# A change to a kernel

A Trainium2 kernel in Tile for eight cores. Each change is traced through the code before it is run; then its result is given, and at the end why.

## The inputs

From the reference program:

~~~python
kernel_name = 'mk_metaformer_d1_conv_nhwc512_r4_fe1062'
_drawn_inputs = setup_float32
def setup_float32(seed: int=0):
    np.random.seed(seed)
    _w = jnp.asarray
    def _rec_inputs():
        import jax
        import jax.numpy as jnp
        _gk = jax.random.key(0)
        x = -0.000125 + 0.9999 * jax.random.normal(jax.random.fold_in(_gk, 1), (16, 16, 16, 128), jnp.float32)
        return x
    x = _rec_inputs()
    def _L0_conv_setup():
        import jax, jax.numpy as jnp
        import numpy as np
        B, H, W, C = (16, 16, 16, 128)
        DIM, VDIM = (64, 64)
        key = jax.random.key(0)
        ks = jax.random.split(key, 5)
        s = 0.02
        return {'x': jax.random.normal(ks[0], (B, H, W, C), jnp.float32), 'Wq': jax.random.normal(ks[1], (C, DIM), jnp.float32) * s, 'bq': jnp.zeros((DIM,), jnp.float32), 'Wk': jax.random.normal(ks[2], (C, VDIM), jnp.float32) * s, 'bk': jnp.zeros((VDIM,), jnp.float32), 'Wv': jax.random.normal(ks[3], (C, VDIM), jnp.float32) * s, 'bv': jnp.zeros((VDIM,), jnp.float32), 'Wr': jax.random.normal(ks[4], (DIM, C), jnp.float32) * s, 'br': jnp.zeros((C,), jnp.float32)}
    _L0_conv_all = _L0_conv_setup()
    _L0_conv_in = {k: v for k, v in _L0_conv_all.items() if k in ('Wq', 'bq', 'Wk', 'bk', 'Wv', 'bv', 'Wr', 'br')}
    del _L0_conv_all
    def _L0_ffn_setup():
        import jax, jax.numpy as jnp
        import numpy as np
        NUM_EXPERTS = 8
        TOP_K = 2
        key = jax.random.key(0)
        ks = jax.random.split(key, 6)
        B, S, D, F, E = (2, 512, 128, 384, NUM_EXPERTS)
        scale = 0.02
        return {'x': jax.random.normal(ks[0], (B, S, D), dtype=jnp.float32), 'Wg': jax.random.normal(ks[1], (D, E), dtype=jnp.float32) * scale, 'W1': jax.random.normal(ks[2], (E, D, F), dtype=jnp.float32) * scale, 'W2': jax.random.normal(ks[3], (E, F, D), dtype=jnp.float32) * scale, 'W3': jax.random.normal(ks[4], (E, D, F), dtype=jnp.float32) * scale, 'b3': jax.random.normal(ks[5], (E, F), dtype=jnp.float32) * scale}
    _L0_ffn_all = _L0_ffn_setup()
    _L0_ffn_in = {k: v for k, v in _L0_ffn_all.items() if k in ('Wg', 'W1', 'W2', 'W3', 'b3')}
    del _L0_ffn_all
    return {'x': x, 'L0_conv_Wq': _L0_conv_in['Wq'], 'L0_conv_bq': _L0_conv_in['bq'], 'L0_conv_Wk': _L0_conv_in['Wk'], 'L0_conv_bk': _L0_conv_in['bk'], 'L0_conv_Wv': _L0_conv_in['Wv'], 'L0_conv_bv': _L0_conv_in['bv'], 'L0_conv_Wr': _L0_conv_in['Wr'], 'L0_conv_br': _L0_conv_in['br'], 'L0_ffn_Wg': _L0_ffn_in['Wg'], 'L0_ffn_W1': _L0_ffn_in['W1'], 'L0_ffn_W2': _L0_ffn_in['W2'], 'L0_ffn_W3': _L0_ffn_in['W3'], 'L0_ffn_b3': _L0_ffn_in['b3']}
def setup_float32(seed=0):
    import zlib
    import numpy as np
    out = dict(_drawn_inputs(seed))
    spreads = {'L0_conv_bq': (0.0, 0.8),
     'L0_conv_bk': (0.0, 0.8),
     'L0_conv_bv': (0.0, 0.8),
     'L0_conv_br': (0.0, 0.1)}
    factors = {'L0_conv_Wq': 8.0,
     'L0_conv_Wk': 8.0,
     'L0_conv_Wv': 8.0,
     'L0_conv_Wr': 8.0,
     'L0_ffn_Wg': 8.0,
     'L0_ffn_W1': 7.884,
     'L0_ffn_W2': 7.832,
     'L0_ffn_W3': 7.863,
     'L0_ffn_b3': 8.0}
    for name, (base, spread) in spreads.items():
        noise = np.random.default_rng([zlib.crc32(name.encode()), seed]).standard_normal(out[name].shape)
        drawn = base * np.exp(spread * noise) if base else spread * noise
        out[name] = jnp.asarray(drawn.astype(out[name].dtype))
    for name, factor in factors.items():
        out[name] = (out[name] * factor).astype(out[name].dtype)
    return out
def setup_inputs():
    return {k: jnp.asarray(v).astype(jnp.bfloat16) for k, v in setup_float32(0).items()}
~~~

## The kernel

This version passes the check below.

~~~python
import concourse.bass as bass
import concourse.tile as tile
from concourse import mybir
from concourse.masks import make_identity
BF = mybir.dt.bfloat16
F32 = mybir.dt.float32
ALU = mybir.AluOpType
ACTF = mybir.ActivationFunctionType
AX = mybir.AxisListType
NB = 2
TOK = 256
C = 128
DIM = 64
E = 8
F = 384
NF = 3
GC = 144
SENTINEL = 3.0e38
def input_shard_spec():
    return {"x": (("core_a", "core_b", "hbm"), None, None, None)}
def kernel(tc, ins, outs):
    nc = tc.nc
    out = outs[0]
    with (
        tc.sbuf_pool(name="const", bufs=1) as cp,
        tc.sbuf_pool(name="work", bufs=2) as wp,
        tc.sbuf_pool(name="moe", bufs=8) as mp,
        tc.psum_pool(name="acc", bufs=1) as accp,
        tc.psum_pool(name="hg", bufs=2) as hgp,
        tc.psum_pool(name="scr", bufs=1) as scp,
    ):
        x_sb = [cp.tile([128, 2, C], BF, name=f"x{b}") for b in range(NB)]
        wvk = cp.tile([128, 128], BF, name="wvk")
        wq = cp.tile([128, 128], BF, name="wq")
        rw = cp.tile([128, GC], BF, name="rw")
        wg = cp.tile([128, E], BF, name="wg")
        bq = cp.tile([128, 1], BF, name="bq")
        br = cp.tile([128, 1], BF, name="br")
        w1 = cp.tile([128, E, F], BF, name="w1")
        w3n = cp.tile([E, F], BF, name="w3n")
        w3p = cp.tile([128, E, F], BF, name="w3p")
        w2 = cp.tile([128, E, NF, C], BF, name="w2")
        def load_x(b):
            nc.sync.dma_start(
                out=x_sb[b][:],
                in_=ins["x"][b].rearrange("h w c -> (h w) c").rearrange("(p j) c -> p j c" if b == 0 else "(j p) c -> p j c", j=2),
            )
        def load_w(dst, src, e0):
            nc.sync.dma_start(out=dst[:, e0:e0 + 4], in_=src[e0:e0 + 4].rearrange("e d f -> d e f"))
        def load_w2(e0):
            nc.sync.dma_start(out=w2[:, e0:e0 + 4, :, :],
                              in_=ins["L0_ffn_W2"][e0:e0 + 4].rearrange("e (p j) d -> p e j d", j=NF))
        load_x(0)
        nc.sync.dma_start(out=wq[:, 0:DIM], in_=ins["L0_conv_Wq"][:, :])
        load_x(1)
        nc.sync.dma_start(out=rw[0:DIM, 0:128], in_=ins["L0_conv_Wr"][:, :])
        nc.sync.dma_start(out=wg[:], in_=ins["L0_ffn_Wg"][:, :])
        nc.sync.dma_start(out=wvk[:, 0:64], in_=ins["L0_conv_Wk"][:, :])
        nc.sync.dma_start(out=wvk[:, 64:128], in_=ins["L0_conv_Wv"][:, :])
        nc.sync.dma_start(out=br[:], in_=ins["L0_conv_br"][:].rearrange("(p o) -> p o", o=1))
        load_w(w3p, ins["L0_ffn_W3"], 0)
        def load_rest():
            load_w(w1, ins["L0_ffn_W1"], 4)
            load_w2(0)
            load_w2(4)
        def pair(shape, dt, name):
            return [cp.tile(shape, dt, name=f"{name}_{b}") for b in range(NB)]
        warm = cp.tile([1, 8], F32, name="warm")
        ident = cp.tile([128, 128], BF, name="ident")
        zero = cp.tile([128, 256], BF, name="zero")
        nhalf = cp.tile([128, 2], F32, name="nhalf")
        iw = cp.tile([128, 136], BF, name="iw")
        cent = cp.tile([128, 128], BF, name="cent")
        idh = cp.tile([128, 128], BF, name="idh")
        wglo = cp.tile([128, E], BF, name="wglo")
        wrT = cp.tile([128, 128], BF, name="wrT")
        wqT = cp.tile([128, 128], BF, name="wqT")
        wqr = cp.tile([128, GC], BF, name="wqr")
        acc = [accp.tile([128, 2, 136], F32, name=f"acc{b}") for b in range(NB)]
        st = pair([128, 2, 9], F32, "st")
        mv = pair([128, 2, 2], F32, "mv")
        rs = pair([128, 2], F32, "rs")
        xn = pair([128, 2, C], BF, "xn")
        xnT = pair([128, TOK], BF, "xnT")
        xT = pair([128, TOK], BF, "xT")
        nm = pair([128, 1], F32, "nm")
        ex = pair([128, TOK], BF, "ex")
        sm = pair([128, 1], F32, "sm")
        rv = pair([128, 1], F32, "rv")
        kx = pair([128, 3, 64], BF, "kx")
        xq = pair([128, 2, GC], BF, "xq")
        vm = pair([128, TOK], BF, "vm")
        m_sb = pair([128, GC], BF, "m_sb")
        st2 = pair([128, 2, 9], F32, "st2")
        mv2 = pair([128, 2, 2], F32, "mv2")
        rs2 = pair([128, 2], F32, "rs2")
        xt = pair([128, 2, C], BF, "xt")
        xtT = pair([128, 2, 128], BF, "xtT")
        xt1 = pair([128, 2, 128], BF, "xt1")
        lg = pair([128, 2, 8], F32, "lg")
        m8 = pair([128, 2, 8], F32, "m8")
        half = pair([128, 2], F32, "half")
        rep = pair([128, 2, 8], F32, "rep")
        nb = pair([128, 2], F32, "nb")
        nmr = pair([128, 2], F32, "nmr")
        th = pair([128, 2, 8], F32, "th")
        mask = pair([128, 2, 8], F32, "mask")
        cw = pair([128, 136], BF, "cw")
        cT = pair([8, 2, 128], BF, "cT")
        cb = pair([128, E, 2, 128], BF, "cb")
        xC = pair([128, E, 2, 128], BF, "xC")
        g_last = cp.tile([128, 4, 128], BF, name="g_last")
        P = {}
        small = [nc.vector, nc.gpsimd]
        def scr(b, shape, dt, name):
            return scp.tile(shape, dt, name=name, tag=f"scr{b}")
        def rstd(r, var):
            nc.gpsimd.tensor_tensor(r, var, nhalf[:, 0:r.shape[1]], op=ALU.pow)
        def set_eps(s, eps):
            nc.vector.memset(s[:, :, 6:8], 0.0)
            nc.vector.memset(s[:, :, 8:9], 128.0 * eps)
        def stats(b):
            for j in range(2):
                nc.vector.bn_stats(out=st[b][:, j, 0:6], in_=x_sb[b][:, j, :])
            for j in range(2):
                nc.vector.bn_aggr(out=mv[b][:, j, :], in_=st[b][:, j, :])
        def x_norm(b, j):
            nc.vector.tensor_scalar(
                xn[b][:, j, :], x_sb[b][:, j, :], mv[b][:, j, 0:1], rs[b][:, j:j + 1], op0=ALU.subtract, op1=ALU.mult)
        def x_transpose(b):
            pt = P["pt2", b] = hgp.tile([128, 2, 128], BF, name="pt2", tag="ph")
            for j in range(2):
                nc.tensor.transpose(pt[:, j, :], x_sb[b][:, j, :], ident[:])
        def xT_copy(b):
            nc.scalar.copy(xT[b][:], P["pt2", b][:].rearrange("p j t -> p (j t)"))
        def xn_transpose(b):
            pt = P["pt", b] = scr(b, [128, 2, 128], BF, "pt")
            for j in range(2):
                nc.tensor.transpose(pt[:, j, :], xn[b][:, j, :], ident[:])
        def xnT_copy(b):
            nc.vector.tensor_copy(xnT[b][:], P["pt", b][:].rearrange("p j t -> p (j t)"))
        def kv(b):
            pk = P["pk", b] = scr(b, [128, 512], F32, "pk")
            nc.tensor.matmul(pk[:, 0:TOK], lhsT=wvk[:], rhs=xnT[b][:], start=True, stop=True)
        def kv_max(b):
            nc.vector.tensor_reduce(nm[b][:], P["pk", b][:, 0:TOK], axis=AX.X, op=ALU.max, negate=True)
        def kv_exp(b):
            nc.scalar.activation(out=ex[b][:], in_=P["pk", b][:, 0:TOK], func=ACTF.Exp, bias=nm[b][:], scale=1.0, accum_out=sm[b][:])
        def k_transpose(b):
            pt = P["pt3", b] = scr(b, [128, 2, 128], BF, "pt3")
            for j in range(2):
                nc.tensor.transpose(pt[:, j, :], ex[b][:, j * 128:(j + 1) * 128], ident[:])
        def kx_copy(b):
            nc.vector.tensor_copy(kx[b][:, 0:2, :], P["pt3", b][:, :, 0:64])
        def kv_recip(b):
            nc.vector.reciprocal(rv[b][:], sm[b][:])
        def v_norm(b):
            small[b].tensor_scalar(vm[b][0:64, :], ex[b][64:128, :], rv[b][64:128, :], None, op0=ALU.mult)
        def q_mm(b):
            pq = P["pq", b]
            for j in range(2):
                nc.tensor.matmul(pq[:, j, :], lhsT=xnT[b][:, j * 128:(j + 1) * 128], rhs=wqr[:], start=False, stop=True, skip_group_check=True)
        def q_bias(b):
            pq = P["pq", b] = hgp.tile([128, 2, GC], F32, name="pq", tag="ph")
            nc.tensor.matmul(pq[:], lhsT=bq[:].to_broadcast([128, 128]), rhs=rw[:].unsqueeze(1).to_broadcast([128, 2, GC]),
                             start=True, stop=False, skip_group_check=True)
        def m_mm(b):
            P["pm", b] = scr(b, [128, 512], F32, "pm") if b == 0 else hgp.tile([128, 512], F32, name="pm", tag="ph")
            pm = P["pm", b]
            for j in range(2):
                nc.tensor.matmul(pm[:, 0:GC], lhsT=kx[b][:, j:j + 2, :].rearrange("p j k -> p (j k)"), rhs=xq[b][:, j, :], start=(j == 0), stop=(j == 1))
        def m_scale(b):
            if b == 0:
                nc.vector.tensor_scalar_mul(m_sb[b][:], P["pm", b][:, 0:GC], rv[b][:])
            else:
                nc.scalar.mul(m_sb[b][:], P["pm", b][:, 0:GC], rv[b][:])
        def acc_base(b):
            brb = br[:].to_broadcast([128, 128])
            kw = dict(stop=False, skip_group_check=True)
            nc.tensor.matmul(acc[b][:], lhsT=brb, rhs=iw[:].unsqueeze(1).to_broadcast([128, 2, 136]), start=True, **kw)
            nc.tensor.matmul(acc[b][:, :, 128:136], lhsT=brb, rhs=wglo[:].unsqueeze(1).to_broadcast([128, 2, 8]), start=False, **kw)
            for j in range(2):
                xTj = xT[b][:, j * 128:(j + 1) * 128]
                nc.tensor.matmul(acc[b][:, j, :], lhsT=xTj, rhs=iw[:], start=False, **kw)
                nc.tensor.matmul(acc[b][:, j, 128:136], lhsT=xTj, rhs=wglo[:], start=False, **kw)
        def acc_attn(b):
            for j in range(2):
                vj = vm[b][:, j * 128:(j + 1) * 128]
                nc.tensor.matmul(acc[b][:, j, :], lhsT=vj, rhs=m_sb[b][:, 0:136], start=False, stop=False, skip_group_check=True)
                nc.tensor.matmul(acc[b][:, j, 128:136], lhsT=vj, rhs=m_sb[b][:, 136:144], start=False, stop=True, skip_group_check=True)
        def prep_wg():
            ps = P["g0"] = hgp.tile([128, 512], F32, name="g0", tag="pg")
            nc.tensor.matmul(ps[:, 0:8], lhsT=cent[:], rhs=wg[:], start=True, stop=True)
        def prep_wg_copy():
            nc.vector.tensor_copy(iw[:, 128:136], P["g0"][:, 0:8])
            nc.vector.tensor_sub(wglo[:], P["g0"][:, 0:8], iw[:, 128:136])
        def prep_t():
            ps = hgp.tile([128, 512], BF, name="g2", tag="ph")
            nc.tensor.transpose(ps[:, 0:128], wq[:], ident[:])
            nc.scalar.copy(wqT[:], ps[:, 0:128])
        def prep_rt():
            ps = hgp.tile([128, 512], BF, name="g1", tag="ph")
            nc.tensor.transpose(ps[:, 0:128], rw[:, 0:128], ident[:])
            nc.scalar.copy(wrT[:], ps[:, 0:128])
        def prep_rg():
            ps = hgp.tile([128, 512], F32, name="g3", tag="pg")
            nc.tensor.matmul(ps[:, 0:8], lhsT=wrT[:], rhs=iw[:, 128:136], start=True, stop=False)
            nc.tensor.matmul(ps[:, 0:8], lhsT=wrT[:], rhs=wglo[:], start=False, stop=True)
            P["rg"] = ps
        def prep_rg_copy():
            ps = P["rg"]
            nc.vector.tensor_copy(rw[:, 128:136], ps[:, 0:8])
            nc.vector.tensor_sub(rw[:, 136:144], ps[:, 0:8], rw[:, 128:136])
        def prep_qr():
            ps = P["qr"] = hgp.tile([128, 512], F32, name="g4", tag="ph")
            nc.tensor.matmul(ps[:, 0:GC], lhsT=wqT[:], rhs=rw[:], start=True, stop=True)
        def prep_qr_copy():
            nc.scalar.copy(wqr[:], P["qr"][:, 0:GC])
        w3neg = tc.dram_tile([E * F], BF, name="w3neg")
        def w3_neg():
            nc.scalar.mul(w3n[:], w3n[:], -1.0)
            nc.sync.dma_start(out=w3neg[:].rearrange("(p f) -> p f", p=E), in_=w3n[:])
            load_w(w3p, ins["L0_ffn_W3"], 4)
            load_w(w1, ins["L0_ffn_W1"], 0)
        def w3_fold(e0):
            n = 4 * F
            nc.gpsimd.dma_start(out=w3p[0:127, e0:e0 + 4, :].rearrange("p e f -> p (e f)"),
                                in_=w3neg[e0 * F:e0 * F + n].rearrange("(o f) -> o f", o=1).to_broadcast([127, n]),
                                accum_op=ALU.add)
        def w3_bias():
            nc.sync.dma_start(out=w3p[127:128, :, :], in_=ins["L0_ffn_b3"].rearrange("e f -> (e f)").rearrange("(o e f) -> o e f", o=1, e=E))
        def pe_keep_busy(n, w=256):
            for _ in range(n):
                nc.tensor.matmul(acc[1][:].rearrange("p j c -> p (j c)")[:, 0:w], lhsT=zero[:, 0:128], rhs=zero[:, 0:w], start=True, stop=True)
        def ln_stats(b):
            for j in range(2):
                nc.vector.bn_stats(out=st2[b][:, j, 0:6], in_=acc[b][:, j, 0:128])
        def ln_aggr(b):
            for j in range(2):
                nc.vector.bn_aggr(out=mv2[b][:, j, :], in_=st2[b][:, j, :])
            for j in ((slice(0, 1), slice(1, 2)) if b == 0 else (slice(0, 2),)):
                rstd(rs2[b][:, j], mv2[b][:, j, 1])
        def gate_lg(b):
            (nc.vector.tensor_copy if b == 0 else nc.scalar.copy)(lg[b][:], acc[b][:, :, 128:136])
        def gate_top(b, part):
            if part == 0:
                for j in range(2):
                    nc.vector.max(out=m8[b][:, j, :], in_=lg[b][:, j, :])
            else:
                nc.vector.tensor_add(half[b][:], m8[b][:, :, 0], m8[b][:, :, 1])
                nc.vector.memset(m8[b][:, :, 2:8], SENTINEL)
        def gate_match(b, js=(0, 1)):
            for j in js:
                nc.vector.match_replace(out=rep[b][:, j, :], in_to_replace=m8[b][:, j, :], in_values=lg[b][:, j, :],
                                        imm_value=-SENTINEL)
        def gate_mask(b, j=slice(0, 2)):
            nc.vector.tensor_tensor(mask[b][:, j], rep[b][:, j], lg[b][:, j], op=ALU.not_equal)
        def gate_bias(b, j=slice(0, 2)):
            nc.vector.scalar_tensor_tensor(nb[b][:, j], in0=half[b][:, j], scalar=-0.5, in1=rs2[b][:, j], op0=ALU.mult, op1=ALU.mult)
        def ln_apply(b, j):
            nc.vector.tensor_scalar(xt[b][:, j, :], acc[b][:, j, 0:128], mv2[b][:, j, 0:1], rs2[b][:, j:j + 1],
                                    op0=ALU.subtract, op1=ALU.mult)
        def ln_bias(b):
            nc.vector.scalar_tensor_tensor(nmr[b][:], in0=mv2[b][:, :, 0], scalar=-1.0, in1=rs2[b][:], op0=ALU.mult, op1=ALU.mult)
        def ln_apply_act(b, j):
            nc.scalar.activation(out=xt[b][:, j, :], in_=acc[b][:, j, 0:128], func=ACTF.Identity,
                                 scale=rs2[b][:, j:j + 1], bias=nmr[b][:, j:j + 1])
        def xt_transpose_1():
            pt = P["pt4", 1] = scr(0, [128, 2, 128], BF, "pt4")
            for j in range(2):
                nc.tensor.transpose(pt[:, j, :], xt[1][:, j, :], ident[:])
        def xtT_copy_1():
            nc.vector.tensor_copy(xtT[1][:], P["pt4", 1][:])
            nc.gpsimd.tensor_copy(xt1[1][0:127], xtT[1][0:127])
        def gate_tanh(b, js=(0, 1)):
            for j in js:
                nc.scalar.activation(out=th[b][:, j, :], in_=lg[b][:, j, :], func=ACTF.Tanh,
                                     scale=rs2[b][:, j:j + 1], bias=nb[b][:, j:j + 1])
        def xt_transpose(b, j):
            pt = P["pt4", b, j] = hgp.tile([128, 128], BF, name="pt4", tag="pg")
            nc.tensor.transpose(pt[:], xt[b][:, j, :], ident[:])
        def xtT_copy(b, j):
            nc.vector.tensor_copy(xtT[b][:, j, :], P["pt4", b, j][:])
        def xt1_copy(b, j):
            if j == 0:
                nc.vector.tensor_copy(xt1[b][0:127, j, :], P["pt4", b, j][0:127, :])
            else:
                nc.gpsimd.tensor_copy(xt1[b][0:127, j, :], xtT[b][0:127, j, :])
        def gate_cw(b, j=slice(0, 2)):
            nc.vector.scalar_tensor_tensor(cw[b][:, 0:16].rearrange("p (j e) -> p j e", j=2)[:, j, :], in0=th[b][:, j, :], scalar=1.0,
                                           in1=mask[b][:, j, :], op0=ALU.add, op1=ALU.mult)
        def gate_cwT(b, js=(0, 1)):
            pt = P["pt5", b] = scr(b, [128, 2, 128], BF, "pt5")
            for j in js:
                nc.tensor.transpose(pt[:, j, :], cw[b][:, 8 * j:8 * j + 128], ident[:])
        def gate_cT(b, j=slice(0, 2)):
            nc.scalar.mul(cT[b][:, j, :], P["pt5", b][0:8, j, :], 0.5)
        def bcast_pe(b, j, e0, n, t):
            pb = P["pb", b, j, e0] = scr(t, [128, n, 128], F32, "pb")
            for i in range(n):
                nc.tensor.matmul(pb[:, i, :], lhsT=cw[b][:, 8 * j + e0 + i:8 * j + e0 + i + 1].to_broadcast([128, 128]), rhs=idh[:], start=True, stop=True)
        def xc_dve(b, j, e0, i0, n):
            nc.vector.tensor_mul(xC[b][:, e0 + i0:e0 + i0 + n, j, :], P["pb", b, j, e0][:, i0:i0 + n, :],
                                 xt1[b][:, j:j + 1, :].to_broadcast([128, n, 128]))
        def cb_act(b, j, e0, i0, n):
            nc.scalar.copy(cb[b][:, e0 + i0:e0 + i0 + n, j, :], P["pb", b, j, e0][:, i0:i0 + n, :])
        def xc_pool(b, js, e0, n):
            for e in range(e0, e0 + n):
                nc.gpsimd.tensor_mul(xC[b][:, e, js, :], xt1[b][:, js, :], cb[b][:, e, js, :])
        def bcast_dma(b, j0, e0, e1=E):
            for e in range(e0, e1):
                nc.sync.dma_start(out=cb[b][:, e, j0:, :], in_=cT[b][e:e + 1, j0:, :].unsqueeze(1).to_broadcast([1, 128, 2 - j0, 128]))
        NU = E * NF // 4
        NT = 4 * NU
        acts = {}
        def unit(k):
            t, u = divmod(k, NU)
            return t // 2, t % 2, [divmod(4 * u + i, NF) for i in range(4)], u == NU - 1
        def moe_h(k, act=True):
            if k >= NT:
                return
            b, j, ef, _ = unit(k)
            ph = P["h", k] = hgp.tile([128, 4, 128], F32, name="ph", tag="ph")
            for i, (e, f) in enumerate(ef):
                nc.tensor.matmul(ph[:, i, :], lhsT=w1[:, e, f::NF], rhs=xtT[b][:, j, :], start=True, stop=True)
            if act:
                moe_s(k)
        def moe_s(k):
            s = P["s", k] = mp.tile([128, 4, 128], BF, name="s")
            nc.scalar.activation(out=s[:], in_=P["h", k][:], func=ACTF.Silu)
        def moe_g(k, act=True):
            if k >= NT:
                return
            b, j, ef, _ = unit(k)
            pg = P["g", k] = hgp.tile([128, 4, 128], F32, name="pg", tag="pg") if k < NT - 1 else scr(0, [128, 4, 128], F32, "pg")
            for i, (e, f) in enumerate(ef):
                nc.tensor.matmul(pg[:, i, :], lhsT=w3p[:, e, f::NF], rhs=xC[b][:, e, j, :], start=True, stop=True)
            if act:
                moe_act(k)
        def moe_act(k):
            act = P["act", k] = mp.tile([128, 4, 128], BF, name="act")
            if k < NT - 1:
                nc.vector.tensor_mul(act[:], P["g", k][:], P["s", k][:])
            else:
                for i in (0, 2):
                    nc.scalar.copy(g_last[:, i:i + 2, :], P["g", k][:, i:i + 2, :])
                for i in (0, 2):
                    nc.vector.tensor_mul(act[:, i:i + 2, :], g_last[:, i:i + 2, :], P["s", k][:, i:i + 2, :])
        def moe_o(k):
            if k < 0:
                return
            b, j, ef, last = unit(k)
            act = P["act", k]
            for i, (e, f) in enumerate(ef):
                nc.tensor.matmul(acc[b][:, j, 0:128], lhsT=act[:, i, :], rhs=w2[:, e, f, :],
                                 start=False, stop=(last and i == 3), skip_group_check=True)
        ET = mybir.EngineType
        tok = out.rearrange("b h w c -> (b h w) c").rearrange("(r t) c -> t r c", r=8)
        LO = [0, TOK, TOK + 128, TOK + 192]
        HI = LO[1:] + [2 * TOK]
        dests = [tok[0:TOK].rearrange("(p j) r c -> p r j c", j=2)]
        dests += [tok[LO[i]:HI[i]].rearrange("(q t) r c -> q r t c", t=2) for i in range(1, 4)]
        every = [cp.tile([(HI[i] - LO[i]) // 2, 8, 2, C], BF, name=f"every{i}") for i in range(4)]
        ys = [cp.tile([128, w], BF, name=f"y{i}") for i, w in enumerate((2 * C, C, C))]
        srcs = [ys[0][:], ys[1][:], ys[2][0:64, :], ys[2][64:128, :]]
        with tc.collective(replica_groups=[list(range(8))], shared_outs=[t[:] for t in every], sems=4) as cc:
            def send(i):
                cc.remote_dma_broadcast_einops(every[i][:], srcs[i], remote_sem=cc.sems[i],
                                                repeat="R p (j c) -> S p R j c" if i == 0 else "R (q t) c -> S q R t c",
                                                sizes={"j": 2} if i == 0 else {"t": 2})
            def store(i):
                cc.wait_inc(cc.sems[i], 16, acquire=[every[i][:]])
                (nc.scalar if i == 3 else nc.sync).dma_start(out=dests[i], in_=every[i][:])
            with tc.manual_schedule(engines={ET.PE, ET.Activation, ET.DVE, ET.Pool, ET.SP}):
                nc.vector.memset(warm[:], 0.0)
                nc.scalar.activation(out=warm[:], in_=warm[:], func=ACTF.Exp)
                nc.vector.memset(zero[:], 0.0)
                nc.vector.memset(nhalf[:], -0.5)
                for b in range(NB):
                    set_eps(st[b], 1e-6)
                    set_eps(st2[b], 1e-5)
                nc.vector.memset(wq[:, DIM:128], 0.0)
                nc.vector.memset(rw[DIM:128, 0:128], 0.0)
                nc.vector.memset(bq[DIM:128, :], 0.0)
                for b in range(NB):
                    nc.vector.memset(kx[b][:, 2, :], 0.0)
                    nc.vector.memset(vm[b][DIM:128, :], 0.0)
                    nc.vector.memset(cw[b][:, 16:136], 0.0)
                    nc.vector.memset(xt1[b][:], 1.0)
                make_identity(nc, ident[:])
                nc.gpsimd.dma_start(out=w3n[:], in_=ins["L0_ffn_W3"][:, 127, :])
                nc.gpsimd.dma_start(out=bq[0:DIM, :], in_=ins["L0_conv_bq"][:].rearrange("(p o) -> p o", o=1))
                pe_keep_busy(8)
                stats(0)
                rstd(rs[0][:], mv[0][:, :, 1])
                x_transpose(0)
                xT_copy(0)
                nc.vector.tensor_copy(iw[:, 0:128], ident[:])
                nc.vector.tensor_scalar_mul(idh[:], ident[:], 0.5)
                nc.vector.tensor_scalar_add(cent[:], ident[:], -1.0 / 128.0)
                prep_t()
                pe_keep_busy(3)
                stats(1)
                x_transpose(1)
                prep_rt()
                w3_neg()
                xT_copy(1)
                prep_wg()
                pe_keep_busy(1)
                pe_keep_busy(1, 128)
                x_norm(0, 0)
                x_norm(0, 1)
                rstd(rs[1][:], mv[1][:, :, 1])
                w3_fold(0)
                w3_fold(4)
                w3_bias()
                load_rest()
                prep_wg_copy()
                xn_transpose(0)
                pe_keep_busy(1, 64)
                xnT_copy(0)
                prep_rg()
                prep_rg_copy()
                kv(0)
                pe_keep_busy(1, 128)
                prep_qr()
                pe_keep_busy(2)
                prep_qr_copy()
                q_bias(0)
                kv_max(0)
                kv_exp(0)
                x_norm(1, 0)
                q_mm(0)
                nc.scalar.copy(xq[0][:], P["pq", 0][:])
                x_norm(1, 1)
                xn_transpose(1)
                k_transpose(0)
                acc_base(0)
                nc.scalar.copy(xnT[1][:], P["pt", 1][:].rearrange("p j t -> p (j t)"))
                kx_copy(0)
                kv_recip(0)
                m_mm(0)
                kv(1)
                q_bias(1)
                q_mm(1)
                nc.scalar.copy(xq[1][:], P["pq", 1][:])
                v_norm(0)
                m_scale(0)
                kv_max(1)
                kv_exp(1)
                acc_attn(0)
                pe_keep_busy(4)
                k_transpose(1)
                nc.scalar.activation(out=warm[:], in_=ex[1][0:1, 0:8], func=ACTF.Silu)
                ln_stats(0)
                ln_aggr(0)
                pe_keep_busy(4)
                gate_lg(0)
                gate_top(0, 0)
                nc.vector.tensor_copy(kx[1][:, 0:2, :], P["pt3", 1][:, :, 0:64])
                m_mm(1)
                pe_keep_busy(1)
                acc_base(1)
                gate_top(0, 1)
                kv_recip(1)
                v_norm(1)
                gate_match(0, (0,))
                gate_bias(0, slice(0, 1))
                gate_tanh(0, (0,))
                m_scale(1)
                ln_apply(0, 0)
                gate_match(0, (1,))
                gate_mask(0, slice(0, 1))
                ln_apply(0, 1)
                gate_bias(0, slice(1, 2))
                gate_tanh(0, (1,))
                gate_cw(0, slice(0, 1))
                gate_mask(0, slice(1, 2))
                xt_transpose(0, 0)
                xt_transpose(0, 1)
                xtT_copy(0, 0)
                xt1_copy(0, 0)
                xtT_copy(0, 1)
                gate_cw(0, slice(1, 2))
                bcast_pe(0, 0, 0, 2, 0)
                xc_dve(0, 0, 0, 0, 2)
                moe_h(0)
                bcast_pe(0, 0, 2, 2, 1)
                xc_dve(0, 0, 2, 0, 2)
                xt1_copy(0, 1)
                moe_h(1)
                moe_g(0)
                gate_cwT(0, (1,))
                gate_cT(0, 1)
                bcast_dma(0, 1, 0)
                bcast_pe(0, 0, 4, 4, 1)
                cb_act(0, 0, 4, 0, 2)
                xc_pool(0, 0, 4, 2)
                moe_g(1)
                moe_h(2)
                acc_attn(1)
                moe_h(3)
                cb_act(0, 0, 4, 2, 2)
                xc_pool(0, 0, 6, 2)
                nc.vector.bn_stats(out=st2[1][:, 0, 0:6], in_=acc[1][:, 0, 0:128])
                for k in range(NT):
                    if k < NT - 4:
                        moe_g(k + 2)
                    if k == 6:
                        gate_cwT(1)
                        gate_cT(1)
                        bcast_dma(1, 0, 2)
                        bcast_dma(1, 1, 0, 2)
                    if k == 3 * NU - 1:
                        moe_o(k)
                        nc.scalar.copy(ys[1][:], acc[1][:, 0, 0:128])
                        send(1)
                        moe_h(k + 4)
                        continue
                    moe_h(k + 4)
                    if k == NT - 5:
                        moe_g(k + 3)
                        moe_g(k + 4)
                    moe_o(k)
                    if k == 0:
                        nc.vector.bn_stats(out=st2[1][:, 1, 0:6], in_=acc[1][:, 1, 0:128])
                        ln_aggr(1)
                        gate_lg(1)
                        xc_pool(0, 1, 0, E)
                    elif k == 1:
                        gate_top(1, 0)
                    elif k == 2:
                        gate_top(1, 1)
                        gate_bias(1)
                        gate_match(1)
                        gate_tanh(1, (0,))
                    elif k == 3:
                        gate_mask(1)
                        ln_bias(1)
                        gate_tanh(1, (1,))
                    elif k == 4:
                        gate_cw(1)
                        ln_apply_act(1, 0)
                    elif k == 5:
                        ln_apply(1, 1)
                    elif k == 6:
                        xt_transpose_1()
                        xtT_copy_1()
                        xc_pool(1, 0, 2, 2)
                        xc_pool(1, slice(0, 2), 4, E - 4)
                        xc_pool(1, 1, 0, 4)
                    elif k == 7:
                        bcast_pe(1, 0, 0, 2, 1)
                    elif k == 8:
                        xc_dve(1, 0, 0, 0, 2)
                    if k == 2 * NU - 1:
                        nc.scalar.copy(ys[0][:].rearrange("p (j c) -> p j c", j=2), acc[0][:, :, 0:128])
                        send(0)
                    elif k == NT - 1:
                        nc.vector.tensor_copy(ys[2][:], acc[1][:, 1, 0:128])
                        send(2)
                        send(3)
            for i in range(4):
                store(i)
~~~

## The check

Each version is built for the chip and then run in the instruction-level simulator with its race detector on. The run must end, and the outputs must be finite and agree with the reference within bounds. A version can fail by a data race, a semaphore race, a deadlock, NaN or inf, wrong values, a read of memory that it has not written, or a refusal by the build. The simulator fills memory that was never written with NaN and refuses most reads of bytes that still belong to an earlier tile. Tile gives a tile its slot at its first write; tiles of one tag take their slots in the order in which the code first writes them, while other ready work may be reordered; a deadlock over slots is found when the kernel is built.

## Change 1, to the kernel above

~~~diff
--- before.py
+++ after.py
@@ -37,7 +37,7 @@
         bq = cp.tile([128, 1], BF, name="bq")
         br = cp.tile([128, 1], BF, name="br")
         w1 = cp.tile([128, E, F], BF, name="w1")
-        w3n = cp.tile([E, F], BF, name="w3n")
+        w3n = cp.tile([128, E * F // 128], BF, name="w3n")
         w3p = cp.tile([128, E, F], BF, name="w3p")
         w2 = cp.tile([128, E, NF, C], BF, name="w2")
         def load_x(b):
@@ -57,8 +57,8 @@
         nc.sync.dma_start(out=wg[:], in_=ins["L0_ffn_Wg"][:, :])
         nc.sync.dma_start(out=wvk[:, 0:64], in_=ins["L0_conv_Wk"][:, :])
         nc.sync.dma_start(out=wvk[:, 64:128], in_=ins["L0_conv_Wv"][:, :])
+        load_w(w3p, ins["L0_ffn_W3"], 0)
         nc.sync.dma_start(out=br[:], in_=ins["L0_conv_br"][:].rearrange("(p o) -> p o", o=1))
-        load_w(w3p, ins["L0_ffn_W3"], 0)
         def load_rest():
             load_w(w1, ins["L0_ffn_W1"], 4)
             load_w2(0)
@@ -219,7 +219,7 @@
         w3neg = tc.dram_tile([E * F], BF, name="w3neg")
         def w3_neg():
             nc.scalar.mul(w3n[:], w3n[:], -1.0)
-            nc.sync.dma_start(out=w3neg[:].rearrange("(p f) -> p f", p=E), in_=w3n[:])
+            nc.sync.dma_start(out=w3neg[:].rearrange("(p f) -> p f", p=128), in_=w3n[:])
             load_w(w3p, ins["L0_ffn_W3"], 4)
             load_w(w1, ins["L0_ffn_W1"], 0)
         def w3_fold(e0):
@@ -388,7 +388,8 @@
                     nc.vector.memset(cw[b][:, 16:136], 0.0)
                     nc.vector.memset(xt1[b][:], 1.0)
                 make_identity(nc, ident[:])
-                nc.gpsimd.dma_start(out=w3n[:], in_=ins["L0_ffn_W3"][:, 127, :])
+                nc.gpsimd.dma_start(out=w3n[:].rearrange("(e a) f -> e a f", e=E),
+                                    in_=ins["L0_ffn_W3"][:, 127, :].rearrange("e (a f) -> e a f", a=128 // E))
                 nc.gpsimd.dma_start(out=bq[0:DIM, :], in_=ins["L0_conv_bq"][:].rearrange("(p o) -> p o", o=1))
                 pe_keep_busy(8)
                 stats(0)
@@ -407,7 +408,7 @@
                 xT_copy(1)
                 prep_wg()
                 pe_keep_busy(1)
-                pe_keep_busy(1, 128)
+                pe_keep_busy(1, 160)
                 x_norm(0, 0)
                 x_norm(0, 1)
                 rstd(rs[1][:], mv[1][:, :, 1])
~~~

### Trace

1. Hunks in order.
 - `w3n` changes from `[8, 384]` to `[128, 24]` BF (8·384/128 = 24), in const pool `cp`.
 - `load_w(w3p, ..., 0)` moves ahead of the `br` load on the sync queue.
 - The store to `w3neg` is viewed with `p=128` instead of `p=E`.
 - The Pool load of `w3n` gets `"(e a) f -> e a f"` on the SBUF side and `"e (a f) -> e a f"`, a=16, on the DRAM side.
 - One `pe_keep_busy` goes from width 128 to 160 on `acc[1]`.

2. Shapes of the new load. The source `ins["L0_ffn_W3"][:, 127, :]` is [8, 384]. Split with a=16 it is [8, 16, 24], with steps 128·384 = 49152, 24 and 1. The destination is [8, 16, 24] over 128 rows of 24. The counts agree at 3072 elements. First trip: e=0, a=0 goes to row 0. Middle trip: e=3, a=5 goes to row 53 and takes W3[3,127,120:144]. Last trip: e=7, a=15 goes to row 127 and takes columns 360 to 383. All 128 rows are named once.

3. Does the DRAM scratch keep its layout? Row p, column f lands at flat p·24+f. With p = 16e+a this is 384e+24a+f, which is e·F plus the column. For row 53 it is 1272 = 3·384+120. `w3_fold(0)` reads flat 0..1535 and `w3_fold(4)` reads 1536..3071, matching experts 0–3 and 4–7. The fold therefore receives the same numbers in the same places as before.

4. Is the destination pattern legal? Its dim 0 steps 16 partitions and its dim 1 steps one partition. The Trainium skill's DMA page warns that an SBUF-side pattern whose non-leading dim steps whole partitions builds and then mis-addresses, since later steps are applied inside the partition given by dim 0. Taken literally, e=0, a=1 would land 48 bytes further on partition 0, past `w3n`'s 48-byte row, and rows 1–15 would remain unwritten before `nc.scalar.mul(w3n[:], w3n[:], -1.0)`. That would be a read of unwritten memory.

5. Does that literal case hold here? The page's example is `(k p) f -> p k f`, where dims cannot be joined. Here the two outer steps are 16 rows × 8 and one row × 16, which describe the single run of 128 partitions exactly, in order. Joined, dim 0 is one row × 128 and the pattern is the plain tile. Whether the builder joins them, or the simulator addresses flat rows, is not in the printed lines. This stays open as the one real risk. The page says such a pattern builds, so a refusal is not the expected form.

6. Who touches `w3n`? The Pool load writes it, `nc.scalar.mul` reads and rewrites it in place, and the sync store reads it. Tile derives these dependencies from the tile accesses. The mul is on 128 partitions by 24 with SBUF operands and an immediate, which is legal on ScalarE. The tile shrinks from 768 to 48 bytes per partition, so space cannot get worse.

7. The `br` swap. `br` is first read in `acc_base(0)`, and `w3p[:, 0:4]` is first touched again by `w3_fold(0)`, an accumulating DMA. Both are tracked by tile, and the fold must follow the load of the same bytes. The DMA page warns that a queue does not order two DMAs, so the closure is Tile's dependency wait and not queue position. `w3_bias()` writes row 127, which the fold's `w3p[0:127, ...]` excludes; it must wait for the `load_w` calls that also write row 127, again through `w3p`.

8. Width 160. `acc[1]` is [128, 2, 136] F32, 272 columns or 1088 bytes, inside one 2 KiB bank. The slice `[:, 0:160]` and `zero[:, 0:160]` (256 wide) are in range. The data is zero, and `acc_base(1)` opens later with `start=True` over all 272 columns, clearing the bits and overwriting. This warm-up leaves no value behind.

9. Is the schedule affected? All changed instructions keep their place on their engines, except the two adjacent sync loads. Neither issues behind anything dependent on the other, so no new cycle forms. No collective semaphore or pool tag is altered.

10. Weighing. Arithmetic, scratch layout, PSUM and ordering all close. The riskiest access is the split-partition destination of `w3n[:].rearrange("(e a) f -> e a f", e=E)`; its outer dims fold to one contiguous 128-partition step, covering every row read by the mul. A pass is forecast, with a read of unwritten `w3n` rows as the main alternative.

Verdict before the run: it passes the check (chance of passing: 66 in 100).

### Result

The version read memory that it had not written, or went out of bounds.

~~~text
concourse.bass_interp.WorkerFailure: Worker process crashed during simulation: 1 (exit code 1), 2 (exit code 1), 3 (exit code 1), 4 (exit code 1), 5 (exit code 1), 6 (exit code 1), 7 (exit code 1), 8 (exit code 1)
Worker 1 raised ValueError: w3n_121: access pattern [[384, 8], [1, 384]] at element offset 0, with 2-byte elements, spans bytes [0, 768) of each partition, counted from the tensor's first byte there, but the tensor's bytes there are [0, 48). On trn2 a run past the end does not wrap into the next partition: it lands on whatever is allocated after the tensor in the same one. Keep the access inside the tensor, or allocate one tensor that covers the whole range
(The other workers' errors are in this exception's `raised`, and on stderr.)
~~~

## Trying a fix

Step 4 found it. `[[384, 8], [1, 384]]` is `(e a) f`: 384 = 16 · 24, with `a` and `f` merged. Each of eight rows receives 768 bytes where `w3n_121` has 48. One load per expert makes dim 0 step one row.

~~~diff
--- before.py
+++ after.py
@@ -389,6 +389,7 @@
                     nc.vector.memset(xt1[b][:], 1.0)
                 make_identity(nc, ident[:])
-                nc.gpsimd.dma_start(out=w3n[:].rearrange("(e a) f -> e a f", e=E),
-                                    in_=ins["L0_ffn_W3"][:, 127, :].rearrange("e (a f) -> e a f", a=128 // E))
+                for e in range(E):
+                    nc.gpsimd.dma_start(out=w3n[16 * e:16 * e + 16, :],
+                                        in_=ins["L0_ffn_W3"][e, 127, :].rearrange("(a f) -> a f", a=128 // E))
                 nc.gpsimd.dma_start(out=bq[0:DIM, :], in_=ins["L0_conv_bq"][:].rearrange("(p o) -> p o", o=1))
                 pe_keep_busy(8)
~~~

Each load pairs a plain `[16, 24]` destination with a `[16, 24]` source; the eight cover all 128 rows, and row 16e + a still lands at 384e + 24a in `w3neg`. The new risk is seven more Pool DMAs, all of which the one `nc.scalar.mul` must wait for, and the later hunks of the change, which the fault hid. Their shapes and order appear sound, so a pass is likely. Chance of passing: 88 in 100.

The patched version passed the check.

The pass confirms that eight loads with one partition step each cure the fault. The patched version was not run on a chip. The change's `[128, 24]` tile and its other hunks stay. The patch gives up the single load: Pool issues eight small DMAs, and `nc.scalar.mul` depends on all of them. No run tested the `br` swap or the width of 160 alone.

## Why change 1 failed

The deciding rule is on the Trainium skill's DMA page: an SBUF-side pattern takes its partition from dim 0 only. Before the change `w3n[:]` was the plain `[8, 384]` tile, whose dim 0 stepped one row.

By that page a chip would be harmed as well. Partitions 0, 16, …, 112 would each receive 720 bytes beyond the tile, and the other 120 rows would stay unwritten. This was not run on a chip.

The trace in hindsight. Step 2's "All 128 rows are named once" already read the destination as flat rows; with the partition taken from dim 0 alone, the view names only 8 partitions. Step 4 found the place and the rule. Step 5 then set it aside: "Joined, dim 0 is one row × 128 and the pattern is the plain tile". It assumed that e and a would be the dims that join. The printed pattern argues against this. In `[[384, 8], [1, 384]]` e stays alone in dim 0, while a and f join. Without any joining, the a dim still steps whole partitions outside dim 0, and the cited rule forbids that too.

Step 4 placed the failure at the later `nc.scalar.mul`; the check stops earlier, at the DMA's own bounds. Step 3's map of `w3neg` holds, but its conclusion that the fold "receives the same numbers in the same places as before" is false for this load, because 120 rows of `w3n` are never filled. Step 10's claim that the outer dims "fold to one contiguous 128-partition step" is false. The other closures, on scratch layout, the `br` swap and width 160, agree with the patched version's pass.

To carry over. When a DMA's SBUF side is rearranged so that a partition dim splits in two, write out its step and count list and require every partition step to sit in dim 0 and the later dims to stay inside the tensor's bytes of one partition, as `[1, 384]` over a row of 24 does not. Do not count on the split dims being rejoined; put the split on the DRAM side or issue one DMA per block.
